# A change to a kernel

A Trainium2 kernel in raw Bass. Each change is traced through the code before it is run; then its result is given, and at the end why.

## The inputs

From the reference program:

~~~python
kernel_name = 'mk_recurrent_d1_jaxref_r4_ee35cf'
_drawn_inputs = setup_inputs
def setup_inputs(seed: int=0):
    np.random.seed(seed)
    _w = jnp.asarray
    def _L0_attn_setup():
        import jax, jax.numpy as jnp
        import numpy as np
        N_HEADS = 16
        ROPE_BASE = 10000.0
        def _rope(x):
            B, L, H, Dh = x.shape
            half = Dh // 2
            inv_freq = 1.0 / ROPE_BASE ** (jnp.arange(0, half, dtype=jnp.float32) / half)
            ang = jnp.arange(L, dtype=jnp.float32)[:, None] * inv_freq[None, :]
            cos = jnp.concatenate([jnp.cos(ang), jnp.cos(ang)], axis=-1).astype(x.dtype)
            sin = jnp.concatenate([jnp.sin(ang), jnp.sin(ang)], axis=-1).astype(x.dtype)
            cos = cos[None, :, None, :]
            sin = sin[None, :, None, :]
            x1, x2 = (x[..., :half], x[..., half:])
            rot = jnp.concatenate([-x2, x1], axis=-1)
            return x * cos + rot * sin
        key = jax.random.key(seed)
        k1, k2, k3 = jax.random.split(key, 3)
        B, L, D = (2, 512, 256)
        x = jax.random.normal(k1, (B, L, D), dtype=jnp.float32)
        w_qkv = jax.random.normal(k2, (3 * D, D), dtype=jnp.float32) * D ** (-0.5)
        w_out = jax.random.normal(k3, (D, D), dtype=jnp.float32) * D ** (-0.5)
        return {'x': x, 'w_qkv': w_qkv, 'w_out': w_out}
    _L0_attn_in = _L0_attn_setup()
    def _L0_ffn_setup():
        import jax, jax.numpy as jnp
        import numpy as np
        B, S, H, E, D = (4, 1024, 256, 8, 64)
        key = jax.random.key(seed)
        k0, k1, k2, k3, k4 = jax.random.split(key, 5)
        scale_h = 1.0 / np.sqrt(H)
        scale_d = 1.0 / np.sqrt(D)
        return {'x': jax.random.normal(k0, (B, S, H), dtype=jnp.float32), 'gate_w': jax.random.normal(k1, (E, H), dtype=jnp.float32) * scale_h, 'wg': jax.random.normal(k2, (E, H, D), dtype=jnp.float32) * scale_h, 'wu': jax.random.normal(k3, (E, H, D), dtype=jnp.float32) * scale_h, 'wd': jax.random.normal(k4, (E, D, H), dtype=jnp.float32) * scale_d}
    _L0_ffn_in = _L0_ffn_setup()
    _d = {'L0_attn_x': _L0_attn_in['x'], 'L0_attn_w_qkv': _L0_attn_in['w_qkv'], 'L0_attn_w_out': _L0_attn_in['w_out'], 'L0_ffn_gate_w': _L0_ffn_in['gate_w'], 'L0_ffn_wg': _L0_ffn_in['wg'], 'L0_ffn_wu': _L0_ffn_in['wu'], 'L0_ffn_wd': _L0_ffn_in['wd']}
    _x0 = _d['L0_attn_x']
    _d['L0_attn_x'] = jax.random.normal(jax.random.fold_in(jax.random.key(seed), 1), (2, 2048, 256), dtype=_x0.dtype)
    del _x0
    return _d
def setup_inputs(seed=0):
    import zlib
    import numpy as np
    out = dict(_drawn_inputs(seed))
    spreads = {}
    factors = {}
    for name, (base, spread) in spreads.items():
        noise = np.random.default_rng([zlib.crc32(name.encode()), seed]).standard_normal(out[name].shape)
        drawn = base * np.exp(spread * noise) if base else spread * noise
        out[name] = jnp.asarray(drawn.astype(out[name].dtype))
    for name, factor in factors.items():
        out[name] = (out[name] * factor).astype(out[name].dtype)
    return out
~~~

## The kernel

This version passes the check below. Parts that the changes do not touch are left out, as marked.

~~~python
import concourse.bass as bass
from concourse import mybir
from contextlib import ExitStack
def layer_kernel(nc, x_in, w_in, wout_in, wg_in, wu_in, wd_in, rope_in, ident_in, rank_in, out):
    F32, BF16 = mybir.dt.float32, mybir.dt.bfloat16
    ALU, ACT, AX = mybir.AluOpType, mybir.ActivationFunctionType, mybir.AxisListType
    B, L, D = 2, 2048, 256
    H, DH = 16, 16
    E, DE = 8, 64
    P = 128
    NT = B * L // P
    GT = 4
    NG = NT // GT
    W = GT * P
    KC = D // P
    NX = 4
    EC = E * DE // P
    QK = 2 * D
    VG = D + E
    NPART = 3
    QPARTS = (0, 0, 0, 1, 1, 1, 2)
    KPARTS = (0, 1, 2, 0, 1, 2, 0)
    KR = DH * len(QPARTS)
    KS = KR + NPART
    NM = NPART * 2 * KC
    HM = NM // 2
    NH = B * H
    KB = L // P
    QT = L // W
    SCALE = DH ** -0.5
    EPS = 1e-5
    STORES = QT + 1
    LOADS = 7
# ... lines 34 to 36 left out
    with ctx:
        def sb(name, shape, dt=F32):
            return ctx.enter_context(nc.sbuf_tensor(name, shape, dt))
        def sem(name):
            return ctx.enter_context(nc.semaphore(name))
        parts_d = nc.dram_tensor("parts_d", (NPART, 2, D, B * L), BF16, kind="Internal").ap()
        shift_d = nc.dram_tensor("shift_d", (NPART, NH * L), BF16, kind="Internal").ap()
        onum_d = nc.dram_tensor("onum_d", (B, D, L), F32, kind="Internal").ap()
        orec_d = nc.dram_tensor("orec_d", (B, H, L), F32, kind="Internal").ap()
# ... lines 46 to 62 left out
        ARENA = 21504
# ... lines 64 to 111 left out
        ps = ctx.enter_context(nc.psum_tensor("ps", [P, 8, 512], F32))
        def bank_b(i):
            return ps[:, i, :].bitcast(BF16)
# ... lines 115 to 124 left out
        qkv_out = sem("qkv_out")
        rope_done = sem("rope_done")
        pt_done = sem("pt_done")
        pt_out = sem("pt_out")
        parts_stored = sem("parts_stored")
        hit_ready = sem("hit_ready")
        choice_ready = sem("choice_ready")
        g_done = sem("g_done")
        mask_done = sem("mask_done")
        u_done = sem("u_done")
        relu_done = sem("relu_done")
        masked = sem("masked")
        squared = sem("squared")
        inter_ready = sem("inter_ready")
        wd_done = sem("wd_done")
        ey_ready = sem("ey_ready")
        gate_ready = sem("gate_ready")
# ... lines 142 to 144 left out
        a_reduced = [sem(f"a_reduced{i}") for i in range(2)]
# ... lines 146 to 151 left out
        exp_done = [sem(f"exp_done{i}") for i in range(2)]
        pv_done = [sem(f"pv_done{i}") for i in range(2)]
        v_staged = [sem(f"v_staged{i}") for i in range(2)]
        o_out = [sem(f"o_out{i}") for i in range(2)]
        o_stored = [sem(f"o_stored{i}") for i in range(2)]
# ... lines 157 to 161 left out
        NW = 8
        NP = NH // 2
        NB2 = KB // 2
        ENDT = KB // 2
        SETUP_STEPS = 8
        block = ctx.enter_context(nc.Block())
        def stack_loads(eng, b, h, s, done, shift_row=None):
            for qk, stack, order in ((0, qst, QPARTS), (1, kst, KPARTS)):
                for i in range(2):
                    dst = stack[s][3 * DH * i:3 * DH * (i + 1), :]
                    if qk == 0:
                        src = parts_d[order[3 * i], qk, bass.ds(h * DH, DH), bass.ds(b * L, L)]
                        src = src.unsqueeze(0).to_broadcast([3, DH, L])
                    else:
                        src = parts_d[:, qk, bass.ds(h * DH, DH), bass.ds(b * L, L)]
                    eng.dma_start(dst, src).then_inc(done, 16)
                src = parts_d[order[6], qk, bass.ds(h * DH, DH), bass.ds(b * L, L)]
                eng.dma_start(stack[s][6 * DH:7 * DH, :], src).then_inc(done, 16)
            if shift_row is not None:
                eng.dma_start(qst[s][KR:KS, :], shift_d[:, bass.ds(shift_row, L)]).then_inc(done, 16)
        @block.sync
        def _(sp):
            n = NT // NX
            for i in range(NX):
                sp.dma_start(x_sb[:, i * n:(i + 1) * n, :], x_v[:, i * n:(i + 1) * n, :]).then_inc(x_loaded[i], 16)
            with sp.Fori(0, NG) as g:
                sp.wait_ge(pt_out, g * (2 * GT) + 2 * GT)
                sp.dma_start(parts_d.rearrange("a k (c p) t -> p (a k c) t", p=P)[:, :, bass.ds(g * W, W)],
                             pst).then_inc(parts_stored, 16)
            sp.wait_ge(parts_stored, 16 * NG)
            sp.wait_ge(gate_ready, 2 * NG)
            sp.wait_ge(consts_ready, 2)
            def a_pair(b, j, s, pi):
                stack_loads(sp, b, j * 2 + s, s, a_loaded[s])
            for s in range(2):
                a_pair(0, 0, s, 0)
            with sp.Fori(1, H // 2) as j:
                for s in range(2):
                    sp.wait_ge(a_scored, (j * 2 + s - 1) * KB)
                    a_pair(0, j, s, j)
            with sp.Fori(0, H // 2) as j:
                for s in range(2):
                    sp.wait_ge(a_scored, (j * 2 + s + H - 1) * KB)
                    a_pair(1, j, s, j)
            sp.wait_ge(mrow_ready, NPART)
            sp.dma_start(shift_d.rearrange("a (c r q) -> r a c q", r=P, q=P),
                         mrow.rearrange("p a (c q) -> p a c q", q=P)).then_inc(shift_stored, 16)
            sp.wait_ge(shift_stored, 16)
            def load(b, j, s, n):
                stack_loads(sp, b, j * 2 + s, s, loaded[s], shift_row=n * L)
            def store(b, j, s, pi):
                sp.wait_ge(o_out[s], pi + 1)
                h = j * 2 + s
                for c in range(QT):
                    sp.dma_start(onum_d[b, bass.ds(h * DH, DH), c * W:(c + 1) * W],
                                 osb[s][32 * c + 1:32 * c + 1 + DH, :]).then_inc(o_stored[s], 16)
                sp.dma_start(orec_d[b, bass.ds(h, 1), :].rearrange("d (c t) -> (d c) t", c=QT),
                             orc[s][0:P:32, :]).then_inc(o_stored[s], 16)
            for s in range(2):
                load(0, 0, s, s)
            with sp.Fori(1, H // 2) as j:
                for s in range(2):
                    sp.wait_ge(scored_half[1], j * (2 * KB) + (s - 1) * KB)
                    load(0, j, s, j * 2 + s)
                    store(0, j - 1, s, j - 1)
            for s in range(2):
                sp.wait_ge(scored_half[1], H * KB + (s - 1) * KB)
                load(1, 0, s, H + s)
                store(0, H // 2 - 1, s, H // 2 - 1)
            with sp.Fori(1, H // 2) as j:
                for s in range(2):
                    sp.wait_ge(scored_half[1], j * (2 * KB) + (H + s - 1) * KB)
                    load(1, j, s, j * 2 + s + H)
                    store(1, j - 1, s, j + (H // 2 - 1))
            for s in range(2):
                store(1, H // 2 - 1, s, NP - 1)
            for s in range(2):
                sp.wait_ge(o_stored[s], 16 * STORES * NP)
            def end_load(b):
                for c in range(KC):
                    sp.dma_start(onum[:, c, :], onum_d[b, c * P:(c + 1) * P, :]).then_inc(end_loaded, 16)
                    src = orec_d[b, c * P // DH:(c + 1) * P // DH, :].unsqueeze(1).to_broadcast([P // DH, DH, L])
                    sp.dma_start(orec[:, c, :], src).then_inc(end_loaded, 16)
            end_load(0)
            sp.wait_ge(proj_done, ENDT)
            end_load(1)
        @block.scalar
        def _(act):
            for dst, src in ((ident, ident_in), (w_sb, w_in), (wg_sb, wg_in), (wu_sb, wu_in), (rope, rope_in),
                             (rank, rank_in), (wd_sb, wd_in), (wo_sb, wout_in)):
                act.dma_start(dst[:], src).then_inc(weights_loaded, 16)
            act.wait_ge(var_ready, 1)
            nc.scalar.activation(tmp[:, 3, :], tmp[:, 2, :], ACT.Sqrt).then_inc(std_ready, 1)
            def xt_copy(n, s):
                for i in range(2):
                    act.wait_ge(xt_done, n * 2 + (i + 1))
                    nc.scalar.copy(xnT[s][:, :, i * 2 * P:(i + 1) * 2 * P],
                                   ps[:, 6 + i, :].rearrange("p (k t) -> p k t", k=KC)).then_inc(xt_out, 1)
            def group(n, s, has_next):
                if True:
                    act.wait_ge(rope_done, n * GT)
                    act.wait_ge(hit_ready, n)
                for j in range(GT):
                    o = 2 * (j % 2)
                    act.wait_ge(qkv_done, n * GT + (j + 1))
                    nc.scalar.copy(qk_s[j], ps[:, o, :])
                    nc.scalar.activation(qk_q[j], ps[:, o, :], ACT.Square)
                    nc.scalar.copy(v_sb[:, bass.ds(n * GT + j, 1), :], ps[:, o + 1, 0:D].unsqueeze(1))
                    nc.scalar.copy(logit[:, j, :], ps[:, o + 1, D:VG]).then_inc(qkv_out, 1)
                if has_next:
                    xt_copy(n + 1, 1 - s)
                for c in range(EC):
                    act.wait_ge(g_done, n * EC + (c + 1))
                    act.wait_ge(masked, n * EC + max(c - 1, 0))
                    nc.scalar.activation(hid[c % 2], ps[:, 2 * (c % 2), :], ACT.Relu).then_inc(relu_done, 1)
                    for i in range(2):
                        if c == 0 and i == 0:
                            act.wait_ge(parts_stored, n * 16)
                        act.wait_ge(pt_done, (n * GT + c) * 2 + i + 1)
                        nc.scalar.copy(pst[:, i * HM:(i + 1) * HM, c * P:(c + 1) * P],
                                       bank_b(5)[:, 0:HM * P].rearrange("p (m t) -> p m t", m=HM)).then_inc(pt_out, 1)
                        if i == 0:
                            act.wait_ge(masked, n * EC + (c + 1))
                            act.wait_ge(inter_ready, n * EC + max(c - 1, 0))
                            nc.scalar.activation(hid_q[c % 2], hid_m[c % 2], ACT.Square).then_inc(squared, 1)
                for i in range(2):
                    act.wait_ge(gate_ready, n * 2)
                    act.wait_ge(wd_done, n * 2 + (i + 1))
                    nc.scalar.activation(ey[i], ps[:, 6 + i, :].rearrange("p (t d) -> p t d", d=D), ACT.Exp,
                                         scale=-1.0).then_inc(ey_ready, 1)
            xt_copy(0, 0)
            with act.Fori(0, NG // 2 - 1) as gp:
                for s in range(2):
                    group(gp * 2 + s, s, True)
            group(NG - 2, 0, True)
            group(NG - 1, 1, False)
            with act.Fori(0, NP) as pi:
                for s in range(2):
                    for kb in range(KB):
                        g = pi * (2 * KB) + (s * KB + kb)
                        act.wait_ge(pv_done[kb % 2], pi * KB + (s * NB2 + kb // 2))
                        for u in range(2):
                            act.wait_ge(scored_half[u], g + 1)
                            nc.scalar.activation(prob[kb % 2][:, 2 * u * W:2 * (u + 1) * W].rearrange(
                                "p (a t) -> p a t", a=2), ps[:, 2 * u:2 * u + 2, :], ACT.Exp,
                                scale=SCALE).then_inc(exp_done[u], 1)
            for b in range(B):
                for i in range(ENDT):
                    n = b * ENDT + i
                    act.wait_ge(res_ready[i % 2], n // 2 + 1)
                    act.dma_start(out_v[:, 2 * n:2 * n + 2, :], res[i % 2]).then_inc(res_stored[i % 2], 16)
            for i in range(2):
                act.wait_ge(res_stored[i], 16 * B * ENDT // 2)
        @block.vector
        def _(dve):
            base, count = [0], [0]
            def link(ins):
                count[0] += 1
                ins.then_inc(dve_step, 1)
                dve.wait_ge(dve_step, base[0] + count[0])
            def memset_ones():
                for s in range(2):
                    nc.vector.memset(vst[s], 1.0)
                    nc.vector.memset(kst[s][96:KS, :], 1.0).then_inc(consts_ready, 1)
            for i in range(NX):
                dve.wait_ge(x_loaded[i], 16)
                with dve.Fori(0, NT // NX) as t:
                    nc.vector.bn_stats(stats[:, bass.ds(t + i * (NT // NX), 1), :],
                                       x_sb[:, bass.ds(t + i * (NT // NX), 1), :]).then_inc(stats_done, 1)
            dve.wait_ge(stats_done, NT)
            link(nc.vector.tensor_tensor(mean[:], stats[:, :, 1], stats[:, :, 4], ALU.add))
            link(nc.vector.tensor_scalar(mean[:], mean[:], 0.5, None, ALU.mult))
# ... lines 334 to 343 left out
            def norm(n, s, first=False):
                if not first:
                    dve.wait_ge(xt_done, n * 2 - 2)
                for j in range(GT):
                    t = bass.ds(n * GT + j, 1)
                    ins = nc.vector.tensor_scalar(xn[s][:, j, :], x_sb[:, t, :], mean[:, t], rstd[:, t],
                                                  ALU.subtract, ALU.mult)
                ins.then_inc(xn_ready, 1)
            def rotate(n, j):
                t = n * GT + j
                tab = rope[:, bass.ds(t, 1), :]
                hd = DH // 2
                dve.wait_ge(qkv_out, t + 1)
                dve.wait_ge(rope_done, t)
                q2 = qk_s[j].rearrange("p (h d) -> p h d", d=hd)
                q4 = qk_s[j].rearrange("p (h a d) -> p h a d", a=2, d=hd)
                b4 = rb.rearrange("p (h a d) -> p h a d", a=2, d=hd)
# ... lines 361 to 365 left out
                                             tab[:, :, hd:2 * hd].to_broadcast([P, QK // DH, hd]), ALU.mult))
                link(nc.vector.tensor_tensor(rq, ra, rb, ALU.add))
                if j < 2:
                    dve.wait_ge(pt_done, n * (2 * GT))
                else:
                    dve.wait_ge(pt_done, t * 2 - 2)
                part = parts[j % 2]
                link(nc.vector.tensor_copy(part[:, 0, :], rq))
                link(nc.vector.tensor_tensor(ra, rq, part[:, 0, :], ALU.subtract))
                link(nc.vector.tensor_copy(part[:, 1, :], ra))
                nc.vector.tensor_tensor(part[:, 2, :], ra, part[:, 1, :], ALU.subtract).then_inc(rope_done, 1)
            def route(n):
                dve.wait_ge(qkv_out, n * GT + GT)
                dve.wait_ge(hit_ready, n)
                full = [P, GT, E]
                link(nc.vector.tensor_reduce(best, logit, AX.X, ALU.max))
                link(nc.vector.tensor_tensor(hit, logit, best.unsqueeze(2).to_broadcast(full), ALU.is_equal))
                link(nc.vector.tensor_tensor(hit, hit, rank[:].unsqueeze(1).to_broadcast(full), ALU.mult))
                link(nc.vector.tensor_reduce(best, hit, AX.X, ALU.max))
                dve.wait_ge(choice_ready, n)
                nc.vector.tensor_tensor(won, hit, best.unsqueeze(2).to_broadcast(full),
                                        ALU.is_equal).then_inc(hit_ready, 1)
            def expert(n, c):
                m = n * EC + c
                dve.wait_ge(relu_done, m + 1)
                dve.wait_ge(mask_done, m + 1)
                dve.wait_ge(squared, n * EC + max(c - 1, 0))
                nc.vector.tensor_tensor(hid_m[c % 2], hid[c % 2], ps[:, 4, :], ALU.mult).then_inc(masked, 1)
                dve.wait_ge(squared, m + 1)
                dve.wait_ge(u_done, m + 1)
                if c == 0:
                    dve.wait_ge(wd_done, n * 2)
                nc.vector.tensor_tensor(inter[:, c, :], hid_q[c % 2], ps[:, 1 + 2 * (c % 2), :],
                                        ALU.mult).then_inc(inter_ready, 1)
            def silu(n):
                for i in range(2):
                    dve.wait_ge(ey_ready, n * 2 + (i + 1))
                    link(nc.vector.tensor_scalar(ey[i], ey[i], 1.0, None, ALU.add))
                    link(nc.vector.reciprocal(ey[i], ey[i]))
                    nc.vector.tensor_tensor(gate[:, bass.ds(n * GT + 2 * i, 2), :],
                                            ps[:, 6 + i, :].rearrange("p (t d) -> p t d", d=D), ey[i],
                                            ALU.mult).then_inc(gate_ready, 1)
            STEPS = 4 * 5 + 4 + 4
            def group(n, s, has_next):
                rotate(n, 0)
                if has_next:
                    norm(n + 1, 1 - s)
                rotate(n, 1)
                route(n)
                expert(n, 0)
                rotate(n, 2)
                expert(n, 1)
                rotate(n, 3)
                expert(n, 2)
                expert(n, 3)
                silu(n)
            assert count[0] == SETUP_STEPS
            norm(0, 0, first=True)
            with dve.Fori(0, NG // 2 - 1) as gp:
# ... lines 425 to 427 left out
                assert count[0] == 2 * STEPS
            base[0], count[0] = SETUP_STEPS + (NG - 2) * STEPS, 0
            group(NG - 2, 0, True)
            group(NG - 1, 1, False)
            dve.wait_ge(parts_stored, 16 * NG)
            memset_ones()
            with dve.Fori(0, NP) as pi:
                for s in range(2):
                    for t in range(KB):
                        m = pi * (2 * KB) + (s * KB + t)
                        dve.wait_ge(a_scored, m + 1)
                        o = 4 * (t % 2)
                        nc.vector.tensor_reduce(negm[:, bass.ds(m, 1)], ps[:, o:o + 4, :], AX.XY, ALU.max,
                                                negate=True).then_inc(a_reduced[t % 2], 1)
            for i in range(2):
                dve.wait_ge(a_reduced[i], NH * NB2)
            link(nc.vector.tensor_copy(mpart[:, 0, :], negm[:]))
            link(nc.vector.tensor_tensor(mres, negm[:], mpart[:, 0, :], ALU.subtract))
            link(nc.vector.tensor_copy(mpart[:, 1, :], mres))
            nc.vector.tensor_tensor(mpart[:, 2, :], mres, mpart[:, 1, :], ALU.subtract).then_inc(mparts_ready, 1)
            for a in range(NPART):
                dve.wait_ge(mt_done, a + 1)
                nc.vector.tensor_copy(mrow[:, a, :], bank_b(a)[:, 0:NH * KB]).then_inc(mrow_ready, 1)
            with dve.Fori(0, NP) as pi:
                for s in range(2):
                    dve.wait_ge(pv_done[1], pi * KB + (s + 1) * NB2)
                    dve.wait_ge(o_stored[s], pi * (16 * STORES))
                    nc.vector.tensor_copy(osb[s], ps[:, 4 + s, :])
                    for c in range(QT):
                        ins = nc.vector.reciprocal(orc[s][32 * c:32 * c + 1, :], ps[32 * c:32 * c + 1, 4 + s, :])
                    ins.then_inc(o_out[s], 1)
            base[0], count[0] = base[0] + count[0], 0
            for b in range(B):
# ... lines 461 to 473 left out
                                            ALU.add).then_inc(res_ready[i % 2], 1)
        @block.gpsimd
        def _(pool):
            with pool.Fori(0, NG) as n:
                pool.wait_ge(hit_ready, n + 1)
                pool.wait_ge(mask_done, n * EC)
                many = won.unsqueeze(3).to_broadcast([P, GT, E, DE])
                nc.gpsimd.tensor_tensor(choice, many, many, ALU.mult).then_inc(choice_ready, 1)
            def stage(b, j, s, pi):
                pool.wait_ge(o_out[s], pi)
                h = j * 2 + s
                pool.wait_ge(consts_ready, 2)
                nc.gpsimd.tensor_copy(vst[s][:, :, 1:1 + DH],
                                      v_sb[:, b * KB:(b + 1) * KB, bass.ds(h * DH, DH)]).then_inc(v_staged[s], 1)
            pool.wait_ge(consts_ready, 2)
            for b in range(B):
                with pool.Fori(0, H // 2) as j:
                    for s in range(2):
                        stage(b, j, s, j + b * (H // 2))
        @block.tensor
        def _(pe):
            pe.wait_ge(weights_loaded, 16 * NW)
            pe.wait_ge(dve_step, SETUP_STEPS)
            def transpose_x(n, s):
                pe.wait_ge(xn_ready, n + 1)
                for j in range(GT):
                    for k in range(KC):
                        last = nc.tensor.transpose(ps[:, 6 + j // 2, (2 * k + j % 2) * P:(2 * k + j % 2 + 1) * P],
                                                   xn[s][:, j, k * P:(k + 1) * P], ident[:])
                    if j % 2:
                        last.then_inc(xt_done, 1)
            def group(n, s, has_next):
                pe.wait_ge(xt_out, n * 2 + 2)
                for j in range(GT):
                    o = 2 * (j % 2)
                    if j < 2:
                        pe.wait_ge(inter_ready, n * EC)
                    else:
                        pe.wait_ge(qkv_out, n * GT + j - 1)
                    for k in range(KC):
                        xt = xnT[s][:, k, j * P:(j + 1) * P]
                        nc.tensor.matmul(ps[:, o, :], xt, w_sb[:, k, 0:QK], start=(k == 0), stop=(k == KC - 1))
                        last = nc.tensor.matmul(ps[:, o + 1, 0:VG], xt, w_sb[:, k, QK:QK + VG],
                                                start=(k == 0), stop=(k == KC - 1))
                    last.then_inc(qkv_done, 1)
                pe.wait_ge(gate_ready, n * 2)
                if has_next:
                    transpose_x(n + 1, 1 - s)
                for c in range(EC):
                    m = n * EC + c
                    o = 2 * (c % 2)
                    if c < 2:
                        pe.wait_ge(qkv_out, n * GT + (c + 3))
                    else:
                        pe.wait_ge(inter_ready, m - 1)
                    for k in range(KC):
                        last = nc.tensor.matmul(ps[:, o, :], wg_sb[:, k, c * P:(c + 1) * P], xnT[s][:, k, :],
                                                start=(k == 0), stop=(k == KC - 1))
                    last.then_inc(g_done, 1)
                    if c == 0:
                        pe.wait_ge(choice_ready, n + 1)
                    pe.wait_ge(masked, m)
                    for j in range(GT):
                        last = nc.tensor.matmul(ps[:, 4, j * P:(j + 1) * P],
                                                choice[:, j, :, :].rearrange("p e d -> p (e d)")[:, c * P:(c + 1) * P],
                                                ident_b[:], start=True, stop=True)
                    last.then_inc(mask_done, 1)
                    for i in range(2):
                        if i == 0:
                            pe.wait_ge(rope_done, m + 1)
                        else:
                            for k in range(KC):
                                last = nc.tensor.matmul(ps[:, o + 1, :], wu_sb[:, k, c * P:(c + 1) * P],
                                                        xnT[s][:, k, :], start=(k == 0), stop=(k == KC - 1))
                            last.then_inc(u_done, 1)
                        pe.wait_ge(pt_out, m * 2 + i)
                        for q in range(HM):
                            a, kc = divmod(i * HM + q, 2 * KC)
                            last = nc.tensor.transpose(bank_b(5)[:, q * P:(q + 1) * P],
                                                       parts[c % 2][:, a, kc * P:(kc + 1) * P], ident_b[:])
                        last.then_inc(pt_done, 1)
                pe.wait_ge(inter_ready, n * EC + EC)
                if has_next:
                    pe.wait_ge(xt_out, n * 2 + 4)
                for j in range(GT):
                    for c in range(EC):
                        last = nc.tensor.matmul(ps[:, 6 + j // 2, (j % 2) * D:(j % 2 + 1) * D],
                                                inter[:, c, j * P:(j + 1) * P], wd_sb[:, c, :],
                                                start=(c == 0), stop=(c == EC - 1))
                    if j % 2:
                        last.then_inc(wd_done, 1)
            transpose_x(0, 0)
            with pe.Fori(0, NG // 2 - 1) as gp:
                for s in range(2):
                    group(gp * 2 + s, s, True)
            group(NG - 2, 0, True)
            group(NG - 1, 1, False)
            pe.wait_ge(pt_out, 2 * NT)
            pe.wait_ge(gate_ready, 2 * NG)
            with pe.Fori(0, NP) as pi:
                for s in range(2):
                    pe.wait_ge(a_loaded[s], pi * (16 * (LOADS - 1)) + 16 * (LOADS - 1))
                    for t in range(KB):
                        pe.wait_ge(a_reduced[t % 2], pi * KB + (s * NB2 + t // 2))
                        for c in range(QT):
                            last = nc.tensor.matmul(ps[:, 4 * (t % 2) + c, :], qst[s][0:KR, t * P:(t + 1) * P],
                                                    kst[s][0:KR, c * W:(c + 1) * W], start=True, stop=True)
                        last.then_inc(a_scored, 1)
            pe.wait_ge(mparts_ready, 1)
            for a in range(NPART):
                for c in range(NH * KB // P):
                    last = nc.tensor.transpose(bank_b(a)[:, c * P:(c + 1) * P], mpart[:, a, c * P:(c + 1) * P],
                                               ident_b[:])
                last.then_inc(mt_done, 1)
            pe.wait_ge(mrow_ready, NPART)
            def score(s, kb, g):
                for u in range(2):
                    pe.wait_ge(exp_done[u], g)
                    for c in (2 * u, 2 * u + 1):
                        last = nc.tensor.matmul(ps[:, c, :], kst[s][0:KS, kb * P:(kb + 1) * P],
                                                qst[s][0:KS, c * W:(c + 1) * W], start=True, stop=True)
                    last.then_inc(scored_half[u], 1)
            def pair(pi, last_pair):
                for s in range(2):
                    for kb in range(KB):
# ... lines 599 to 601 left out
                        elif s == 0:
                            pe.wait_ge(loaded[1], (pi + 1) * (16 * LOADS))
                            score(1, 0, g + 1)
                        elif not last_pair:
                            pe.wait_ge(loaded[0], (pi + 2) * (16 * LOADS))
                            score(0, 0, g + 1)
                        if kb == 0:
                            pe.wait_ge(v_staged[s], pi + 1)
                            pe.wait_ge(o_out[s], pi)
                        for c in range(QT):
                            if c % 2 == 0:
                                pe.wait_ge(exp_done[c // 2], g + 1)
                            last = nc.tensor.matmul(ps[32 * c:32 * (c + 1), 4 + s, :], vst[s][:, kb, :],
                                                    prob[kb % 2][:, c * W:(c + 1) * W],
                                                    start=(kb == 0), stop=(kb == KB - 1))
                        last.then_inc(pv_done[kb % 2], 1)
            pe.wait_ge(loaded[0], 16 * LOADS)
            score(0, 0, 0)
# ... lines 620 to 634 left out
def kernel(L0_attn_x, L0_attn_w_qkv, L0_attn_w_out, L0_ffn_gate_w, L0_ffn_wg, L0_ffn_wu, L0_ffn_wd):
# ... lines 636 to 639 left out
    def rows(a):
        return np.ascontiguousarray(a.reshape(-1, 128, a.shape[-1]).transpose(1, 0, 2))
# ... lines 642 to 647 left out
    arrays = {
# ... lines 649 to 654 left out
        "rope": np.tile(rows(table), (1, x.shape[0], 1)),
        "ident": np.eye(128, dtype=np.float32),
        "rank": np.tile(np.arange(e, 0, -1, dtype=np.float32), (128, 1)),
# ... lines 658 to 660 left out
    for name, a in arrays.items():
        feed[f"in_{name}"] = a
        args.append(nc.dram_tensor(f"in_{name}", a.shape, mybir.dt.from_np(a.dtype), kind="ExternalInput").ap())
    args.append(nc.dram_tensor("out", x.shape, mybir.dt.float32, kind="ExternalOutput").ap())
# ... lines 665 to 668 left out
~~~

## The check

Each version is built for the chip and then run in the instruction-level simulator with its race detector on. The run must end, and the outputs must be finite and agree with the reference within bounds. A version can fail by a data race, a semaphore race, a deadlock, NaN or inf, wrong values, a read of memory that it has not written, or a refusal by the build. The simulator fills memory that was never written with NaN and refuses most reads of bytes that still belong to an earlier tile.

## Change 1, to the kernel above

~~~diff
--- before.py
+++ after.py
@@ -164,6 +164,10 @@
         NB2 = KB // 2
         ENDT = KB // 2
         SETUP_STEPS = 8
+        from_one = [rope_done, hit_ready, masked, parts_stored, squared, inter_ready, gate_ready, pt_done, qkv_out,
+                    pt_out, wd_done, mask_done, *pv_done, *exp_done, *o_out, *o_stored, *a_reduced]
+        def past(n):
+            return n + 1
         block = ctx.enter_context(nc.Block())
         def stack_loads(eng, b, h, s, done, shift_row=None):
             for qk, stack, order in ((0, qst, QPARTS), (1, kst, KPARTS)):
@@ -185,11 +189,11 @@
             for i in range(NX):
                 sp.dma_start(x_sb[:, i * n:(i + 1) * n, :], x_v[:, i * n:(i + 1) * n, :]).then_inc(x_loaded[i], 16)
             with sp.Fori(0, NG) as g:
-                sp.wait_ge(pt_out, g * (2 * GT) + 2 * GT)
+                sp.wait_ge(pt_out, past(g * (2 * GT) + 2 * GT))
                 sp.dma_start(parts_d.rearrange("a k (c p) t -> p (a k c) t", p=P)[:, :, bass.ds(g * W, W)],
                              pst).then_inc(parts_stored, 16)
-            sp.wait_ge(parts_stored, 16 * NG)
-            sp.wait_ge(gate_ready, 2 * NG)
+            sp.wait_ge(parts_stored, past(16 * NG))
+            sp.wait_ge(gate_ready, past(2 * NG))
             sp.wait_ge(consts_ready, 2)
             def a_pair(b, j, s, pi):
                 stack_loads(sp, b, j * 2 + s, s, a_loaded[s])
@@ -210,7 +214,7 @@
             def load(b, j, s, n):
                 stack_loads(sp, b, j * 2 + s, s, loaded[s], shift_row=n * L)
             def store(b, j, s, pi):
-                sp.wait_ge(o_out[s], pi + 1)
+                sp.wait_ge(o_out[s], past(pi + 1))
                 h = j * 2 + s
                 for c in range(QT):
                     sp.dma_start(onum_d[b, bass.ds(h * DH, DH), c * W:(c + 1) * W],
@@ -236,7 +240,7 @@
             for s in range(2):
                 store(1, H // 2 - 1, s, NP - 1)
             for s in range(2):
-                sp.wait_ge(o_stored[s], 16 * STORES * NP)
+                sp.wait_ge(o_stored[s], past(16 * STORES * NP))
             def end_load(b):
                 for c in range(KC):
                     sp.dma_start(onum[:, c, :], onum_d[b, c * P:(c + 1) * P, :]).then_inc(end_loaded, 16)
@@ -259,8 +263,8 @@
                                    ps[:, 6 + i, :].rearrange("p (k t) -> p k t", k=KC)).then_inc(xt_out, 1)
             def group(n, s, has_next):
                 if True:
-                    act.wait_ge(rope_done, n * GT)
-                    act.wait_ge(hit_ready, n)
+                    act.wait_ge(rope_done, past(n * GT))
+                    act.wait_ge(hit_ready, past(n))
                 for j in range(GT):
                     o = 2 * (j % 2)
                     act.wait_ge(qkv_done, n * GT + (j + 1))
@@ -272,21 +276,21 @@
                     xt_copy(n + 1, 1 - s)
                 for c in range(EC):
                     act.wait_ge(g_done, n * EC + (c + 1))
-                    act.wait_ge(masked, n * EC + max(c - 1, 0))
+                    act.wait_ge(masked, past(n * EC + max(c - 1, 0)))
                     nc.scalar.activation(hid[c % 2], ps[:, 2 * (c % 2), :], ACT.Relu).then_inc(relu_done, 1)
                     for i in range(2):
                         if c == 0 and i == 0:
-                            act.wait_ge(parts_stored, n * 16)
-                        act.wait_ge(pt_done, (n * GT + c) * 2 + i + 1)
+                            act.wait_ge(parts_stored, past(n * 16))
+                        act.wait_ge(pt_done, past((n * GT + c) * 2 + i + 1))
                         nc.scalar.copy(pst[:, i * HM:(i + 1) * HM, c * P:(c + 1) * P],
                                        bank_b(5)[:, 0:HM * P].rearrange("p (m t) -> p m t", m=HM)).then_inc(pt_out, 1)
                         if i == 0:
-                            act.wait_ge(masked, n * EC + (c + 1))
-                            act.wait_ge(inter_ready, n * EC + max(c - 1, 0))
+                            act.wait_ge(masked, past(n * EC + (c + 1)))
+                            act.wait_ge(inter_ready, past(n * EC + max(c - 1, 0)))
                             nc.scalar.activation(hid_q[c % 2], hid_m[c % 2], ACT.Square).then_inc(squared, 1)
                 for i in range(2):
-                    act.wait_ge(gate_ready, n * 2)
-                    act.wait_ge(wd_done, n * 2 + (i + 1))
+                    act.wait_ge(gate_ready, past(n * 2))
+                    act.wait_ge(wd_done, past(n * 2 + (i + 1)))
                     nc.scalar.activation(ey[i], ps[:, 6 + i, :].rearrange("p (t d) -> p t d", d=D), ACT.Exp,
                                          scale=-1.0).then_inc(ey_ready, 1)
             xt_copy(0, 0)
@@ -299,7 +303,7 @@
                 for s in range(2):
                     for kb in range(KB):
                         g = pi * (2 * KB) + (s * KB + kb)
-                        act.wait_ge(pv_done[kb % 2], pi * KB + (s * NB2 + kb // 2))
+                        act.wait_ge(pv_done[kb % 2], past(pi * KB + (s * NB2 + kb // 2)))
                         for u in range(2):
                             act.wait_ge(scored_half[u], g + 1)
                             nc.scalar.activation(prob[kb % 2][:, 2 * u * W:2 * (u + 1) * W].rearrange(
@@ -353,8 +357,8 @@
                 t = n * GT + j
                 tab = rope[:, bass.ds(t, 1), :]
                 hd = DH // 2
-                dve.wait_ge(qkv_out, t + 1)
-                dve.wait_ge(rope_done, t)
+                dve.wait_ge(qkv_out, past(t + 1))
+                dve.wait_ge(rope_done, past(t))
                 q2 = qk_s[j].rearrange("p (h d) -> p h d", d=hd)
                 q4 = qk_s[j].rearrange("p (h a d) -> p h a d", a=2, d=hd)
                 b4 = rb.rearrange("p (h a d) -> p h a d", a=2, d=hd)
@@ -366,17 +370,17 @@
                                              tab[:, :, hd:2 * hd].to_broadcast([P, QK // DH, hd]), ALU.mult))
                 link(nc.vector.tensor_tensor(rq, ra, rb, ALU.add))
                 if j < 2:
-                    dve.wait_ge(pt_done, n * (2 * GT))
+                    dve.wait_ge(pt_done, past(n * (2 * GT)))
                 else:
-                    dve.wait_ge(pt_done, t * 2 - 2)
+                    dve.wait_ge(pt_done, past(t * 2 - 2))
                 part = parts[j % 2]
                 link(nc.vector.tensor_copy(part[:, 0, :], rq))
                 link(nc.vector.tensor_tensor(ra, rq, part[:, 0, :], ALU.subtract))
                 link(nc.vector.tensor_copy(part[:, 1, :], ra))
                 nc.vector.tensor_tensor(part[:, 2, :], ra, part[:, 1, :], ALU.subtract).then_inc(rope_done, 1)
             def route(n):
-                dve.wait_ge(qkv_out, n * GT + GT)
-                dve.wait_ge(hit_ready, n)
+                dve.wait_ge(qkv_out, past(n * GT + GT))
+                dve.wait_ge(hit_ready, past(n))
                 full = [P, GT, E]
                 link(nc.vector.tensor_reduce(best, logit, AX.X, ALU.max))
                 link(nc.vector.tensor_tensor(hit, logit, best.unsqueeze(2).to_broadcast(full), ALU.is_equal))
@@ -388,13 +392,13 @@
             def expert(n, c):
                 m = n * EC + c
                 dve.wait_ge(relu_done, m + 1)
-                dve.wait_ge(mask_done, m + 1)
-                dve.wait_ge(squared, n * EC + max(c - 1, 0))
+                dve.wait_ge(mask_done, past(m + 1))
+                dve.wait_ge(squared, past(n * EC + max(c - 1, 0)))
                 nc.vector.tensor_tensor(hid_m[c % 2], hid[c % 2], ps[:, 4, :], ALU.mult).then_inc(masked, 1)
-                dve.wait_ge(squared, m + 1)
+                dve.wait_ge(squared, past(m + 1))
                 dve.wait_ge(u_done, m + 1)
                 if c == 0:
-                    dve.wait_ge(wd_done, n * 2)
+                    dve.wait_ge(wd_done, past(n * 2))
                 nc.vector.tensor_tensor(inter[:, c, :], hid_q[c % 2], ps[:, 1 + 2 * (c % 2), :],
                                         ALU.mult).then_inc(inter_ready, 1)
             def silu(n):
@@ -429,7 +433,7 @@
             base[0], count[0] = SETUP_STEPS + (NG - 2) * STEPS, 0
             group(NG - 2, 0, True)
             group(NG - 1, 1, False)
-            dve.wait_ge(parts_stored, 16 * NG)
+            dve.wait_ge(parts_stored, past(16 * NG))
             memset_ones()
             with dve.Fori(0, NP) as pi:
                 for s in range(2):
@@ -440,7 +444,7 @@
                         nc.vector.tensor_reduce(negm[:, bass.ds(m, 1)], ps[:, o:o + 4, :], AX.XY, ALU.max,
                                                 negate=True).then_inc(a_reduced[t % 2], 1)
             for i in range(2):
-                dve.wait_ge(a_reduced[i], NH * NB2)
+                dve.wait_ge(a_reduced[i], past(NH * NB2))
             link(nc.vector.tensor_copy(mpart[:, 0, :], negm[:]))
             link(nc.vector.tensor_tensor(mres, negm[:], mpart[:, 0, :], ALU.subtract))
             link(nc.vector.tensor_copy(mpart[:, 1, :], mres))
@@ -450,8 +454,8 @@
                 nc.vector.tensor_copy(mrow[:, a, :], bank_b(a)[:, 0:NH * KB]).then_inc(mrow_ready, 1)
             with dve.Fori(0, NP) as pi:
                 for s in range(2):
-                    dve.wait_ge(pv_done[1], pi * KB + (s + 1) * NB2)
-                    dve.wait_ge(o_stored[s], pi * (16 * STORES))
+                    dve.wait_ge(pv_done[1], past(pi * KB + (s + 1) * NB2))
+                    dve.wait_ge(o_stored[s], past(pi * (16 * STORES)))
                     nc.vector.tensor_copy(osb[s], ps[:, 4 + s, :])
                     for c in range(QT):
                         ins = nc.vector.reciprocal(orc[s][32 * c:32 * c + 1, :], ps[32 * c:32 * c + 1, 4 + s, :])
@@ -474,13 +478,15 @@
                                             ALU.add).then_inc(res_ready[i % 2], 1)
         @block.gpsimd
         def _(pool):
+            for counter in from_one:
+                pool.sem_inc(counter, 1)
             with pool.Fori(0, NG) as n:
-                pool.wait_ge(hit_ready, n + 1)
-                pool.wait_ge(mask_done, n * EC)
+                pool.wait_ge(hit_ready, past(n + 1))
+                pool.wait_ge(mask_done, past(n * EC))
                 many = won.unsqueeze(3).to_broadcast([P, GT, E, DE])
                 nc.gpsimd.tensor_tensor(choice, many, many, ALU.mult).then_inc(choice_ready, 1)
             def stage(b, j, s, pi):
-                pool.wait_ge(o_out[s], pi)
+                pool.wait_ge(o_out[s], past(pi))
                 h = j * 2 + s
                 pool.wait_ge(consts_ready, 2)
                 nc.gpsimd.tensor_copy(vst[s][:, :, 1:1 + DH],
@@ -507,32 +513,32 @@
                 for j in range(GT):
                     o = 2 * (j % 2)
                     if j < 2:
-                        pe.wait_ge(inter_ready, n * EC)
+                        pe.wait_ge(inter_ready, past(n * EC))
                     else:
-                        pe.wait_ge(qkv_out, n * GT + j - 1)
+                        pe.wait_ge(qkv_out, past(n * GT + j - 1))
                     for k in range(KC):
                         xt = xnT[s][:, k, j * P:(j + 1) * P]
                         nc.tensor.matmul(ps[:, o, :], xt, w_sb[:, k, 0:QK], start=(k == 0), stop=(k == KC - 1))
                         last = nc.tensor.matmul(ps[:, o + 1, 0:VG], xt, w_sb[:, k, QK:QK + VG],
                                                 start=(k == 0), stop=(k == KC - 1))
                     last.then_inc(qkv_done, 1)
-                pe.wait_ge(gate_ready, n * 2)
+                pe.wait_ge(gate_ready, past(n * 2))
                 if has_next:
                     transpose_x(n + 1, 1 - s)
                 for c in range(EC):
                     m = n * EC + c
                     o = 2 * (c % 2)
                     if c < 2:
-                        pe.wait_ge(qkv_out, n * GT + (c + 3))
+                        pe.wait_ge(qkv_out, past(n * GT + (c + 3)))
                     else:
-                        pe.wait_ge(inter_ready, m - 1)
+                        pe.wait_ge(inter_ready, past(m - 1))
                     for k in range(KC):
                         last = nc.tensor.matmul(ps[:, o, :], wg_sb[:, k, c * P:(c + 1) * P], xnT[s][:, k, :],
                                                 start=(k == 0), stop=(k == KC - 1))
                     last.then_inc(g_done, 1)
                     if c == 0:
                         pe.wait_ge(choice_ready, n + 1)
-                    pe.wait_ge(masked, m)
+                    pe.wait_ge(masked, past(m))
                     for j in range(GT):
                         last = nc.tensor.matmul(ps[:, 4, j * P:(j + 1) * P],
                                                 choice[:, j, :, :].rearrange("p e d -> p (e d)")[:, c * P:(c + 1) * P],
@@ -540,19 +546,19 @@
                     last.then_inc(mask_done, 1)
                     for i in range(2):
                         if i == 0:
-                            pe.wait_ge(rope_done, m + 1)
+                            pe.wait_ge(rope_done, past(m + 1))
                         else:
                             for k in range(KC):
                                 last = nc.tensor.matmul(ps[:, o + 1, :], wu_sb[:, k, c * P:(c + 1) * P],
                                                         xnT[s][:, k, :], start=(k == 0), stop=(k == KC - 1))
                             last.then_inc(u_done, 1)
-                        pe.wait_ge(pt_out, m * 2 + i)
+                        pe.wait_ge(pt_out, past(m * 2 + i))
                         for q in range(HM):
                             a, kc = divmod(i * HM + q, 2 * KC)
                             last = nc.tensor.transpose(bank_b(5)[:, q * P:(q + 1) * P],
                                                        parts[c % 2][:, a, kc * P:(kc + 1) * P], ident_b[:])
                         last.then_inc(pt_done, 1)
-                pe.wait_ge(inter_ready, n * EC + EC)
+                pe.wait_ge(inter_ready, past(n * EC + EC))
                 if has_next:
                     pe.wait_ge(xt_out, n * 2 + 4)
                 for j in range(GT):
@@ -568,13 +574,13 @@
                     group(gp * 2 + s, s, True)
             group(NG - 2, 0, True)
             group(NG - 1, 1, False)
-            pe.wait_ge(pt_out, 2 * NT)
-            pe.wait_ge(gate_ready, 2 * NG)
+            pe.wait_ge(pt_out, past(2 * NT))
+            pe.wait_ge(gate_ready, past(2 * NG))
             with pe.Fori(0, NP) as pi:
                 for s in range(2):
                     pe.wait_ge(a_loaded[s], pi * (16 * (LOADS - 1)) + 16 * (LOADS - 1))
                     for t in range(KB):
-                        pe.wait_ge(a_reduced[t % 2], pi * KB + (s * NB2 + t // 2))
+                        pe.wait_ge(a_reduced[t % 2], past(pi * KB + (s * NB2 + t // 2)))
                         for c in range(QT):
                             last = nc.tensor.matmul(ps[:, 4 * (t % 2) + c, :], qst[s][0:KR, t * P:(t + 1) * P],
                                                     kst[s][0:KR, c * W:(c + 1) * W], start=True, stop=True)
@@ -588,7 +594,7 @@
             pe.wait_ge(mrow_ready, NPART)
             def score(s, kb, g):
                 for u in range(2):
-                    pe.wait_ge(exp_done[u], g)
+                    pe.wait_ge(exp_done[u], past(g))
                     for c in (2 * u, 2 * u + 1):
                         last = nc.tensor.matmul(ps[:, c, :], kst[s][0:KS, kb * P:(kb + 1) * P],
                                                 qst[s][0:KS, c * W:(c + 1) * W], start=True, stop=True)
@@ -607,10 +613,10 @@
                             score(0, 0, g + 1)
                         if kb == 0:
                             pe.wait_ge(v_staged[s], pi + 1)
-                            pe.wait_ge(o_out[s], pi)
+                            pe.wait_ge(o_out[s], past(pi))
                         for c in range(QT):
                             if c % 2 == 0:
-                                pe.wait_ge(exp_done[c // 2], g + 1)
+                                pe.wait_ge(exp_done[c // 2], past(g + 1))
                             last = nc.tensor.matmul(ps[32 * c:32 * (c + 1), 4 + s, :], vst[s][:, kb, :],
                                                     prob[kb % 2][:, c * W:(c + 1) * W],
                                                     start=(kb == 0), stop=(kb == KB - 1))
~~~

### Trace

1. Hunks in the diff's order.
- Setup: `from_one` lists 12 single semaphores and five pairs (`pv_done`, `exp_done`, `o_out`, `o_stored`, `a_reduced`); `past(n)` returns `n + 1`.
- sync: waits on `pt_out`, `parts_stored`, `gate_ready`, `o_out`, `o_stored` go up by one.
- scalar: waits on `rope_done`, `hit_ready`, `masked`, `parts_stored`, `pt_done`, `inter_ready`, `gate_ready`, `wd_done`, `pv_done` go up by one.
- vector: waits on `qkv_out`, `rope_done`, `pt_done`, `hit_ready`, `mask_done`, `squared`, `wd_done`, `parts_stored`, `a_reduced`, `pv_done`, `o_stored` go up by one.
- gpsimd: `pool.sem_inc(counter, 1)` for all 22 counters first; then shifted waits on `hit_ready`, `mask_done`, `o_out`.
- tensor: shifted waits on `inter_ready`, `qkv_out`, `gate_ready`, `masked`, `rope_done`, `pt_out`, `a_reduced`, `exp_done`, `o_out`.
No buffer, bank or shape changes.

2. Is any printed wait on a listed semaphore left unshifted? The unshifted printed waits name `xt_done`, `xt_out`, `qkv_done`, `g_done`, `relu_done`, `u_done`, `choice_ready`, `ey_ready`, `a_scored`, `scored_half`, `consts_ready`, `loaded`, `a_loaded`, `v_staged`, `mt_done`, `mrow_ready`, `mparts_ready`, `shift_stored`, `dve_step` and setup or end counters. None is in `from_one`. Lines 334 to 343, 361 to 365, 425 to 427, 461 to 473, 599 to 601 and 620 to 634 are left out, and what they wait on is not guessed.

3. Can the shift hang the kernel? The Pool increments stand before its first wait and depend on nothing, so every counter receives its one. `parts_stored` ends at 16*8 + 1 = 129 and `past(16 * NG)` is 129. `gate_ready` ends at 17 for `past(2 * NG)` = 17. `pt_out` ends at 65 for `past(2 * NT)` = 65. `o_stored[s]` ends at 16*5*16 + 1 = 1281 for the same target. `a_reduced[i]` ends at 32*8 + 1 = 257, again the target. Middle trip n = 3: the DVE wait `past(t + 1)` at t = 12 is 14, which is Pool's one plus thirteen ACT increments. No target is out of reach.

4. Each counter now has two writers: Pool and its old producer. Is Pool's increment ordered before the producer's first one? Otherwise a threshold can be met by different sets of increments. Each is followed through n = 0.
- `rope_done`: DVE itself waits `past(0)` = 1 in `rotate(0, 0)` before incrementing. Ordered.
- `hit_ready`: `route(0)` waits for 1 before its own increment. Ordered.
- `masked`: ACT waits for 1 before the first Relu; DVE waits `relu_done` 1 before `masked`. Ordered.
- `squared`: DVE waits for 1 before the first `hid_m`; ACT squares only after `masked` 2. Ordered.
- `inter_ready`: PE waits for 1 before the first QKV matmul, and all of `inter` descends from that. Ordered.
- `gate_ready`: PE waits for 1 before the expert matmuls, ahead of the first silu. Ordered.
- `pt_done`: DVE waits for 1 before writing `part`, then raises `rope_done`; PE waits `rope_done` 2 before its transposes. Ordered.

5. `qkv_out`: its old waits were `t + 1`, `n * GT + GT`, `n * GT + j - 1` for j of 2 or 3, and `n * GT + (c + 3)`. The smallest is 1, so no old wait had the value 0, and after the shift no wait has the value 1. Does another chain order Pool's increment before ACT's? ACT's first increment stands behind `rope_done` 1, `hit_ready` 1 and `qkv_done` 1. Pool raises those first two at positions one and two of `from_one`.

6. `qkv_done` 1 comes from PE at j = 0, behind `xt_out` 2, `weights_loaded`, `dve_step` and `inter_ready` 1. Pool raises `inter_ready` at position six; `qkv_out` is position nine. Having seen position six says nothing of position nine, since those follow later in Pool's stream. `xt_out` 2 comes from ACT's `xt_copy(0, 0)` behind `xt_done`, itself from PE behind `xn_ready` from DVE; none of those waits on Pool. DVE's first visit to a later counter is in `rotate(0, 0)`, which first waits on `qkv_out` 2. No printed line orders the two.

7. What can meet the wait? On DVE, `dve.wait_ge(qkv_out, past(t + 1))` at t = 0 needs 2. Set one is Pool's increment plus ACT's for j = 0. Set two is ACT's for j = 0 and j = 1: PE for j = 1 takes the branch `j < 2` and waits only `inter_ready` 1, and ACT has no wait on `qkv_out`, so both can precede Pool's. Either set meets the 2. The same holds on PE for `past(n * GT + j - 1)` at j = 2, where 2 is again the target, and on later thresholds as long as Pool's increment remains unordered.

8. Does this harm data? Any count of 2 includes at least one ACT increment, since Pool gives only one. So `qk_s[0]` is written before DVE reads it, and the PSUM bank is drained before PE reuses it. Values hold; the semaphore itself has two unordered incrementers. In time Pool's 22 increments would normally finish well before the weights load, but elapsed time is not a semaphore order. The architecture page of the Trainium skill says engines run in parallel and synchronize only through semaphores.

9. The remaining counters.
- `pt_out`: PE waits for 1 before the transposes that feed ACT's first `pst` copy. Ordered.
- `wd_done`: DVE waits for 1 before `inter[:, 0]`, which PE needs before `wd`. Ordered.
- `mask_done`: Pool's own increment precedes `choice_ready`, on which PE's mask matmul waits. Ordered.
- `pv_done`: ACT waits for 1 on each parity before writing `prob`, and PE waits `exp_done` first. Ordered.
- `exp_done`: `score(0, 0, 0)` waits for 1 on both halves. Ordered.
- `o_out`: PE waits for 1 at kb = 0 before PV. Ordered.
- `a_reduced`: PE waits for 1 on each parity before scoring. Ordered.
Only `qkv_out` lacks this.

10. `parts_stored` and `o_stored` are DMA counters. ACT waits `parts_stored` 1 before the first `pst` copy, so the first DMA follows Pool's one; DVE waits `o_stored[s]` 1 before `osb`, likewise. Is a full transfer still demanded? Target 17 from base 1 needs all 16. The DMA page of the Trainium skill says such a semaphore must be 0 at first DMA use and be waited on in multiples of 16; this departs from that rule, though the count itself is sound. Whether the build or simulator enforces the rule is not shown, so a refusal remains a lesser possibility.

11. Weighing: no deadlock and no data hazard follows from the printed lines. The fault that does follow is on `qkv_out`: Pool's added increment has no order against ACT's first ones, and DVE's first wait for 2 can be met by two different sets. This is a property of the order graph on every schedule, and it is met at the first `rotate`. The forecast is a semaphore race, with a pass possible only if the detector goes by observed arrival, and a refusal over the DMA counters behind that.

Verdict before the run: it fails with a semaphore race (chance of passing: 20 in 100).

### Result

The version failed with a semaphore race.

~~~text
SemaphoreRace: Activation (I-644) increments semaphore 113:qkv_out from 2 to 3 and is not ordered after DVE (I-1487)'s wait for it >= 2, which can be met by Pool (I-2836) (incremented it to 1) and also by this update: on hardware the wait may pass after either.
~~~

## Trying a fix

Step 7 found it, from the gap in steps 5 and 6. I-2836 is Pool's `sem_inc`, I-1487 the wait for 2 at t = 0, and I-644 ACT's second `qkv_out` increment, from 2 to 3. ACT must wait for Pool's one before its first increment.

~~~diff
--- before.py
+++ after.py
@@ -266,4 +266,5 @@
                     act.wait_ge(rope_done, past(n * GT))
                     act.wait_ge(hit_ready, past(n))
+                    act.wait_ge(qkv_out, past(n * GT))
                 for j in range(GT):
                     o = 2 * (j % 2)
~~~

At n = 0 ACT needs 1, which only Pool can supply, so every ACT increment follows Pool's and each later threshold has one set. At group n the target is 4n + 1, Pool's one plus ACT's own earlier 4n, so it cannot hang. The other printed counters already have such a wait ahead of their producer. What remains is the DMA counters that start from one and any wait in left-out lines; both look unlikely to fail. Chance of passing: 88 in 100.

The patched version passed the check.

The run confirms that ACT's wait for Pool's one ends the report; the patched version was not run on a chip. The patch cures the fault, and the whole change stays. For n of 1 and up the new wait adds no order, because `act.wait_ge(rope_done, past(n * GT))` beside it already follows those `qkv_out` increments. That ACT must wait on `qkv_out` itself was said too strongly: listing `qkv_out` before `rope_done` in `from_one` would give the same order through ACT's printed wait for `rope_done` 1. That was not run.

## Why change 1 failed

An increment that a `wait_ge` did not count is safe when it is ordered after the wait, or after the increments that the wait counted; it races when it is ordered after neither and the wait can also be met by it. The message names ACT's second increment, which follows neither DVE's wait nor Pool's increment. Before the change ACT alone raised `qkv_out`, so its own order fixed which increments each count held.

For this counter the checker alone objects: Pool gives only one, and a target of n + 1 always contains at least n ACT increments. By the printed lines the data were safe before the patch too; the patch fixes only which increments each count holds. A chip was not run.

The trace in hindsight. The forecast of a semaphore race was right. Steps 5 to 7 decided it, and they hold. So do the recounts: 22 counters, and end values 129, 17, 65, 1281 and 257.

Step 8's remark that Pool would finish before the weights load is a timing guess, not run. Step 2 set the left-out lines aside. Its list of unshifted waits omits `xn_ready`, which PE waits on in every `transpose_x`; that counter is not in `from_one`, so the step's conclusion stands.

The result settles step 11's doubt whether the detector goes by observed arrival: it goes by order. Step 10's second concern, `parts_stored` and `o_stored` starting at 1, remains in the patched version, so this check accepts it; the DMA page still says such a semaphore must be 0 at first DMA use.

To carry over. When another engine adds a starting increment to a counter and its waits are shifted, check for each wait that every increment it need not count is ordered after that wait or after the increments that it counts. Ordering the old increments after the new one is one way to get this. Look first at a counter whose old waits never had the target 0.
